# A change to a kernel

A Trainium2 kernel in raw Bass. Each change is traced through the code before it is run; then its result is given, and at the end why.

## The inputs

From the reference program:

~~~python
kernel_name = 'mk_conv_preact_d2_conv_nhwc768_r4_8ce5f4'
~~~

The reference program's inputs, by name, type and shape:

~~~text
x: float32 [1, 16, 16, 192]
L0_conv_w_qkv: float32 [576, 192]
L0_conv_b_qkv: float32 [576]
L0_conv_w_pool_q: float32 [3, 3, 1, 16]
L0_conv_w_pool_k: float32 [3, 3, 1, 16]
L0_conv_w_pool_v: float32 [3, 3, 1, 16]
L0_conv_g_q: float32 [16]
L0_conv_b_q: float32 [16]
L0_conv_g_k: float32 [16]
L0_conv_b_k: float32 [16]
L0_conv_g_v: float32 [16]
L0_conv_b_v: float32 [16]
L0_conv_rel_pos_h: float32 [127, 16]
L0_conv_rel_pos_w: float32 [127, 16]
L0_conv_w_proj: float32 [192, 192]
L0_conv_b_proj: float32 [192]
L1_conv_qkv_w: float32 [192, 576]
L1_conv_qkv_b: float32 [576]
L1_conv_FacTu_w: float32 [192, 16]
L1_conv_q_facts_w: float32 [16, 16]
L1_conv_v_facts_w: float32 [16, 16]
L1_conv_FacTv_w: float32 [16, 192]
L1_conv_rel_pos_h: float32 [95, 16]
L1_conv_rel_pos_w: float32 [95, 16]
L1_conv_proj_w: float32 [192, 192]
L1_conv_proj_b: float32 [192]
~~~

## The kernel

This version passes the check below. Parts that the changes do not touch are left out, as marked.

~~~python
from contextlib import ExitStack
import concourse.bass as bass
from concourse import mybir
F32 = mybir.dt.float32
F32R = mybir.dt.float32r
ALU = mybir.AluOpType
ACT = mybir.ActivationFunctionType
AXX = mybir.AxisListType.X
SIDE = 16
TOK = SIDE * SIDE
DIM = 192
HEADS = 12
HD = DIM // HEADS
HALF = DIM // 2
GROUP = 6
QT = TOK // 128
HG = HEADS // 4
PAIRS = HEADS // 2
PARITY = (slice(0, 64), slice(64, 128))
REL = 2 * SIDE - 1
PADDED = SIDE + 2
TAPS = 9
EPS = 1e-5
D_SPLIT = 5
A, B, D, C, E = range(5)
PARTS = {
    A: [(0, 0, 128)],
    B: [(0, DIM, 128)],
    D: [(0, 128, 64), (64, DIM + 128, 64)],
    C: [(0, 2 * DIM, 128)],
    E: [(0, 2 * DIM + 128, 64)],
# ... lines 32 to 38 stand in the diff
MASK = 63
GRP0 = 65
NVEC = GRP0 + HALF
def q_place(h):
    return (A, h) if h < 8 else (D, h - 8)
def k_place(h):
    return (B, h) if h < 8 else (D, h - 4)
def attention_blocks(nc, x_t, w_qkv0, w_qkv1, consts, hots, vectors, neg_hot, rel, lora, biases, v_bias1, w_proj, w_proj_q, out_t):
    with ExitStack() as ctx:
        def sb(name, shape, dt=F32):
            return ctx.enter_context(nc.sbuf_tensor(name, shape, dt))
        def sem(name):
            return ctx.enter_context(nc.semaphore(name))
# ... lines 52 to 63 left out
        w0 = sb("w0", [HALF, 2, 3 * DIM])
        w1 = sb("w1", [HALF, 2, 3 * DIM])
        cst = sb("cst", [128, NCST])
        vec = sb("vec", [128, NVEC])
# ... lines 68 to 73 left out
        rel_w = sb("rel_w", [128, 4, SIDE, 32], F32R)
        lo_w = sb("lo_w", [16, 2 * DIM + 32])
        add_w = sb("add_w", [HALF + 1, 2, 2, HALF])
        lo_t = sb("lo_t", [16, 2, DIM])
# ... lines 78 to 89 stand in the diff
        rstd = sb("rstd", [128, 5, TOK])
        nrm = sb("nrm", [128, 5, TOK])
        full = sb("full", [128, 5, TOK])
        hi = sb("hi", [128, 3, TOK], F32R)
# ... lines 94 to 108 left out
        bank = [ctx.enter_context(nc.psum_tensor(f"bank{i}", [128, 512], F32)) for i in range(8)]
        ring = [bank[1], bank[4], bank[6], bank[0]]
        key_banks = [bank[2], bank[3], bank[2], bank[3]] * 2 + [bank[2], bank[3], bank[4], bank[0]]
        pick_banks = {(0, 0): (bank[6], bank[0]), (0, 1): (bank[2],), (0, 2): (bank[5], bank[5]),
                      (1, 0): (bank[6], bank[0]), (1, 1): (bank[5], bank[3]), (1, 2): (bank[5], bank[5])}
        mt_ps = bank[2][0:66, 0:TOK]
        y_ps = [bank[7][0:HALF, 0:TOK], bank[6][0:HALF, 0:TOK]]
        rows_ps = [bank[7][:, 0:DIM], bank[6][:, 0:DIM]]
        o_ps = [bank[i][:, 0:TOK] for i in (5, 1, 5)]
# ... lines 118 to 124 stand in the diff
        centre = cst[:, CEN0:CEN0 + 128]
# ... lines 126 to 131 stand in the diff
        d_bias = sem("d_bias")
        add_set = sem("add_set")
        x_ones = sem("x_ones")
        d_out = sem("d_out")
# ... lines 136 to 141 left out
        qtaps_set = sem("qtaps_set")
        vtaps_set = sem("vtaps_set")
# ... lines 144 to 147 left out
        lora_t = sem("lora_t")
        lora_c = sem("lora_c")
        lora_w = sem("lora_w")
        w1_set = sem("w1_set")
        padded = sem("padded")
# ... lines 153 to 158 stand in the diff
        logged = sem("logged")
        rstd_set = sem("rstd_set")
        scaled = sem("scaled")
        full_set = sem("full_set")
# ... lines 163 to 185 left out
        o_copied = sems("o_copied")
        summed = sems("summed")
        s_logged, s_rec = sems("s_logged"), sems("s_rec")
        normed = sems("normed")
        y_done = sems("y_done")
        x_set = sem("x_set")
        out_ready = sems("out_ready")
        order0 = [A, B, C, D, E]
        order1 = [A, B, D]
        cen_order = [A, B, D, C, E]
        n_cen = {t: i + 1 for i, t in enumerate(cen_order)}
        place3 = {A: 0, B: 1, D: 2}
        n_padded = {t: i + 1 for i, t in enumerate(order0)}
        def unit_rel_dst(g, r, low):
            return r2[64 * r + 32 * low:64 * r + 32 * low + 32, 2 * g:2 * g + 2, :]
        pick_order = [[(0, 0), (1, 0), (0, 1), (2, 0), (2, 1)],
                      [(0, 0), (0, 1), (1, 0), (1, 1), (2, 0), (2, 1)]]
        def n_picked(b, g, n):
            return pick_order[b].index((g, n)) + 1
        def n_moved_k(b, g):
            return sum((k, 1) in pick_order[b] for k in range(g + 1))
        def ring_bank(g, n):
            return ring[(6 * g + n) % 4]
        def unit_rel_src(g, r):
            return ring_bank(g, r)[0:32, :].rearrange("p (n j) -> p j n", j=2)
        lora_ps = [bank[i][0:HALF, 0:2 * DIM].rearrange("p (t n) -> p t n", t=2) for i in (3, 5)]
        block = ctx.enter_context(nc.Block())
        @block.sync
        def _(sp):
            sp.dma_start(xs[0][0:HALF], x_t.rearrange("(t p) n -> p t n", p=HALF)).then_inc(d_x, 16)
            sp.dma_start(w0[:, :, 0:2 * DIM], w_qkv0.rearrange("(t p) n -> p t n", p=HALF)[:, :, 0:2 * DIM]).then_inc(d_w0, 16)
            sp.dma_start(w0[:, :, 2 * DIM:], w_qkv0.rearrange("(t p) n -> p t n", p=HALF)[:, :, 2 * DIM:]).then_inc(d_w0, 16)
# ... lines 218 to 221 left out
            sp.wait_ge(full_set, n_cen[A])
            sp.wait_ge(mx_zeroed, 3)
            for h in range(8):
                sp.dma_start(q_res[32 * (h % 4):32 * (h % 4) + HD, h // 4, :], full[HD * h:HD * h + HD, A, :]).then_inc(q_own, 16)
            sp.wait_ge(lo_set[0], 2)
            for j in range(2):
                t, i = k_place(4 + 2 * j)
                for k, part in enumerate((hi, lo, hi, lo)):
# ... lines 230 to 236 left out
        def _(pool):
            pool.memset(warm[:], 0.0).then_inc(warm_set, 1)
            pool.memset(pad[:], 0.0).then_inc(zeroed, 1)
# ... lines 240 to 251 left out
            pool.wait_ge(d_cst, 16)
# ... lines 253 to 258 left out
            def windows(b):
                for k in (2 * b, 2 * b + 1):
                    row = relt_s[:, k, 0:1]
                    src = bass.AP(row.tensor, row.offset, [list(row.ap[0]), [1, SIDE], [1, SIDE]])
                    first = 16 * (k % 2)
                    pool.tensor_scalar(rel_w[:, k, :, first:first + 16], src, HD ** 0.5, None, ALU.mult).then_inc(rel_set, 1)
            windows(0)
            def convolve_pool(t, s, first, taps_before, sums_before):
                r = ROWS[t]
                acc = conv_p[0:r, s, :]
                for i, k in enumerate(range(first, TAPS)):
                    src = pad[0:r, t, k // 3:k // 3 + SIDE, k % 3:k % 3 + SIDE]
                    w = vec[0:r, TAP0 + 9 * t + k:TAP0 + 9 * t + k + 1]
                    if i == 0:
                        pool.tensor_scalar(acc.rearrange("p (a c) -> p a c", a=SIDE), src, w, None, ALU.mult).then_inc(p_sum, 1)
                    else:
# ... lines 275 to 277 left out
                        pool.tensor_scalar(tap.rearrange("p (a c) -> p a c", a=SIDE), src, w, None, ALU.mult).then_inc(p_tap, 1)
# ... lines 279 to 282 left out
            pool.wait_ge(padded, n_padded[D])
            convolve_pool(D, 0, D_SPLIT, 0, 0)
            pool.wait_ge(padded, n_padded[E])
            pool.wait_ge(p_sum, TAPS - D_SPLIT)
            convolve_pool(E, 1, 0, TAPS - D_SPLIT - 1, TAPS - D_SPLIT)
            pool.wait_ge(p_sum, 2 * TAPS - D_SPLIT)
            windows(1)
        @block.scalar
        def _(act):
            act.preload_act_table_set("natural_log_exp_and_others")
            act.dma_start(vec[:], vectors).then_inc(d_vec, 16)
            act.dma_start(cst[:], consts).then_inc(d_cst, 16)
# ... lines 295 to 298 left out
            def group_rstd(b):
# ... lines 300 to 302 left out
                act.activation(grstd[:], glog[:], ACT.Exp, scale=-0.5).then_inc(gn_rstd[b], 1)
            def tile_stats(t):
                r, n = ROWS[t], n_cen[t]
                act.wait_ge(centred, n)
                act.activation(sq[0:r, t, :], cen_ps[t][0:r], ACT.Square).then_inc(squared, 1)
            def tile_rstd(t):
                r, n = ROWS[t], n_cen[t]
                act.wait_ge(varied, n)
                act.activation(lnl[0:r, t, :], var_ps[t][0:r], ACT.Ln, bias=vec[0:r, MASK + 1:MASK + 2]).then_inc(logged, 1)
                act.wait_ge(logged, n)
                act.activation(rstd[0:r, t, :], lnl[0:r, t, :], ACT.Exp, scale=-0.5).then_inc(rstd_set, 1)
            def move_q(b, g):
                act.wait_ge(picked[b], n_picked(b, g, 0))
                act.activation(q2[:, 2 * g:2 * g + 2, :], pick_banks[b, g][0][:, :].rearrange("p (j n) -> p j n", j=2),
                               ACT.Copy).then_inc(moved_q[b], 1)
            def move_k(b, g):
                act.wait_ge(picked[b], n_picked(b, g, 1))
                act.activation(k2[:, 2 * g:2 * g + 2, :], pick_banks[b, g][1][:, :].rearrange("p (j n) -> p j n", j=2),
                               ACT.Copy).then_inc(moved_k[b], 1)
            def rel_high(b, g, r):
                act.wait_ge(rel_done[b], 2 * g + r + 1)
                act.activation(unit_rel_dst(g, r, 0), unit_rel_src(g, r), ACT.Copy).then_inc(rel_h[b], 1)
            def copy_maxima(b, g):
# ... lines 326 to 328 left out
                act.activation(mt[0:66, g, :], mt_ps, ACT.Copy).then_inc(max_c[b], 1)
            def exponentials(b, h):
                act.wait_ge(keyed[b], h + 1)
                act.activation(pt[:, h, :, :], key_banks[h][:, :].rearrange("p (k n) -> p k n", k=QT),
                               ACT.Exp, scale=HD ** -0.5).then_inc(exped[b], 1)
            def o_copy(b, g):
                act.wait_ge(weighed[b], g + 1)
                act.activation(os_[:, g, :], o_ps[g], ACT.Copy).then_inc(o_copied[b], 1)
            def group_tail(b, g):
# ... lines 338 to 340 left out
                act.activation(srec[:, g, :], slog[:, g, :], ACT.Exp, scale=-1.0).then_inc(s_rec[b], 1)
            def first_stage(b, between={}):
                move_q(b, 0)
                if 0 in between:
                    between[0]()
                rel_high(b, 0, 0)
                rel_high(b, 0, 1)
                move_k(b, 0)
            def stage(b, s, between={}):
                g = s - 1
                rel_high(b, s, 0)
                copy_maxima(b, g)
                rel_high(b, s, 1)
                if 0 in between:
                    between[0]()
                exponentials(b, 4 * g)
                exponentials(b, 4 * g + 1)
                if g >= 1:
                    o_copy(b, g - 1)
                if 1 in between:
                    between[1]()
                exponentials(b, 4 * g + 2)
                if 2 in between:
                    between[2]()
                exponentials(b, 4 * g + 3)
                if 3 in between:
                    between[3]()
            def last_stage(b):
# ... lines 369 to 371 left out
                if b == 0:
                    tile_rstd(E)
# ... lines 374 to 377 left out
                    v_to_tokens_e()
                exponentials(b, 4 * (HG - 1) + 3)
                group_tail(b, HG - 2)
                group_tail(b, HG - 1)
# ... lines 382 to 392 stand in the diff
                t = order0[i]
                r = ROWS[t]
                act.wait_ge(projected[0], i + 1)
                act.wait_ge(d_vec, 16)
# ... lines 397 to 406 stand in the diff
            def v_to_tokens_e():
                act.wait_ge(v_turned, 2)
                act.wait_ge(ones_set, 1)
# ... lines 410 to 438 stand in the diff
                act.wait_ge(gn_stat[1], t + 1)
                act.activation(xs[1][0:HALF, t, :], y_ps[t], ACT.Copy).then_inc(x_set, 1)
            group_rstd(1)
            def high1(t):
                i = order1.index(t)
                act.wait_ge(projected[1], i + 1)
                act.activation(hi[:, place3[t], :], qkv1_ps[i], ACT.Identity,
                               bias=vec[:, BQKV1 + place3[t]:BQKV1 + place3[t] + 1]).then_inc(hi_set[1], 1)
            high1(A)
            high1(B)
            first_stage(1)
            move_q(1, 1)
            move_k(1, 1)
            high1(D)
            stage(1, 1, {0: lambda: move_q(1, 2)})
            stage(1, 2)
            last_stage(1)
            act.wait_ge(y_done[1], 2)
            act.activation(rows_out[:, 1, :], rows_ps[1], ACT.Copy).then_inc(out_ready[1], 1)
        @block.vector
        def _(dve):
            def stream(b, t):
                return xs[0][0:HALF, t, :] if b == 0 else y_ps[t]
            def group_norm_in(b):
# ... lines 463 to 472 left out
                dve.tensor_tensor(sums[:], mom[:, :, 0], mom[:, :, 0], ALU.mult).then_inc(gn_in[b], 1)
            def group_norm_out(b):
# ... lines 475 to 477 left out
                dve.tensor_tensor(gvar[:], gmean[:], gmean[:], ALU.mult).then_inc(gn_msq[b], 1)
# ... lines 479 to 482 left out
                for t in range(2):
                    if b == 1:
                        dve.wait_ge(x_set, t + 1)
                    dve.tensor_scalar(xn[:, t, :], stream(b, t), gmean[:, t:t + 1], grstd[:, t:t + 1],
                                      ALU.subtract, ALU.mult).then_inc(xn_set[b], 1)
            def normalise(t):
                r, n = ROWS[t], n_cen[t]
                dve.wait_ge(rstd_set, n)
                dve.tensor_tensor(nrm[0:r, t, :], cen_ps[t][0:r], rstd[0:r, t, :], ALU.mult).then_inc(scaled, 1)
                dve.wait_ge(scaled, n)
                dve.tensor_scalar(full[0:r, t, :], nrm[0:r, t, :], vec[0:r, LNG0 + t:LNG0 + t + 1],
                                  vec[0:r, LNB0 + t:LNB0 + t + 1], ALU.mult, ALU.add).then_inc(full_set, 1)
# ... lines 495 to 507 left out
            def o_norm(b, g):
# ... lines 509 to 511 left out
                scaled_o = dve.tensor_tensor(on[:, g, :], o_ps[g] if g == HG - 1 else os_[:, g, :], srec[:, g, :], ALU.mult)
# ... lines 513 to 519 left out
            def stage(b, s, between={}):
                rel_low(b, s, 0)
                if 2 in between:
                    between[2]()
                rel_low(b, s, 1)
                if 0 in between:
                    between[0]()
                maximum(b, 4 * s)
                maximum(b, 4 * s + 1)
                if 1 in between:
                    between[1]()
                maximum(b, 4 * s + 2)
                maximum(b, 4 * s + 3)
            for i in range(2):
                dve.memset(xs[i][HALF:HALF + 1], 1.0).then_inc(x_ones, 1)
            group_norm_in(0)
            group_norm_out(0)
# ... lines 537 to 544 stand in the diff
            dve.scalar_tensor_tensor(out=relt_s[:].rearrange("p a b -> p (a b)"),
                                     in0=relt_hi[:].bitcast(F32).rearrange("p a b -> p (a b)"),
                                     scalar=vec[:, MASK:MASK + 1],
                                     in1=relt[:].rearrange("p a b -> p (a b)"),
                                     op0=ALU.mult, op1=ALU.add).then_inc(rel_split, 1)
            def taps(t, first, last):
                s = (B, D).index(t)
                dst = conv[:, s, :].rearrange("p (a c) -> p a c", a=SIDE)
                for k in range(first, last):
                    src = pad[:, t, k // 3:k // 3 + SIDE, k % 3:k % 3 + SIDE]
                    w = vec[:, TAP0 + 9 * t + k:TAP0 + 9 * t + k + 1]
                    if k == 0:
                        dve.wait_ge(padded, n_padded[t])
                        dve.tensor_scalar(dst, src, w, None, ALU.mult).then_inc(conv_step[s], 1)
                    else:
                        dve.wait_ge(conv_step[s], k)
                        dve.scalar_tensor_tensor(out=dst, in0=src, scalar=w, in1=dst, op0=ALU.mult,
                                                 op1=ALU.add).then_inc(conv_step[s], 1)
            def add_lora(k):
                dve.wait_ge(d_w1, 16)
                dve.wait_ge(lora_w, k + 1)
                for_w = w1[:, :, 2 * DIM * k:2 * DIM * k + DIM]
                dve.tensor_tensor(for_w, lora_ps[k], for_w, ALU.add).then_inc(w1_set, 1)
            def low(t):
                i = place3[t]
                dve.wait_ge(hi_set[0], i + 1)
                dve.tensor_tensor(lo[:, i, :], full[:, t, :], hi[:, i, :].bitcast(F32), ALU.subtract).then_inc(lo_set[0], 1)
            taps(B, 0, TAPS)
            normalise(A)
            dve.wait_ge(d_nhot, 16)
            dve.tensor_copy(ident_r[:], ident).then_inc(id_set, 1)
            dve.tensor_copy(nhot_r[:], nhot[:].rearrange("p (j n) -> p j n", j=2)).then_inc(id_set, 1)
            low(A)
            taps(D, 0, 3)
            def k_in():
                normalise(B)
                low(B)
            def v_to_tokens():
                dve.wait_ge(ones_set, 1)
                dve.wait_ge(v_turned, 1)
                dve.tensor_copy(va[:, :, 0:8, 0:HD],
                                turn_ps[C][:, 0:QT * HD * 8].rearrange("p (q h c) -> p q h c", q=QT, c=HD)).then_inc(v_set[0], 1)
            k_in()
            stage(0, 0, {0: lambda: taps(D, 3, D_SPLIT)})
            add_lora(0)
            stage(0, 1, {0: lambda: normalise(D), 1: lambda: low(D)})
            normalise(C)
            stage(0, 2, {0: v_to_tokens, 2: lambda: move_k(0, 2)})
            normalise(E)
            o_norm(0, HG - 3)
            o_norm(0, HG - 2)
            o_norm(0, HG - 1)
            group_norm_in(1)
            group_norm_out(1)
            add_lora(1)
            def low1(t):
                i = order1.index(t)
                dve.wait_ge(hi_set[1], i + 1)
                dve.scalar_tensor_tensor(out=lo[:, place3[t], :], in0=qkv1_ps[i],
                                         scalar=vec[:, BQKV1 + place3[t]:BQKV1 + place3[t] + 1],
# ... lines 605 to 612 left out
            low1(A)
            low1(B)
            stage(1, 0)
            low1(D)
            v_in()
            stage(1, 1)
            move_k(1, 2)
            stage(1, 2)
# ... lines 621 to 626 left out
        def _(pe):
            warm_row = warm[:, 0:1]
            warm_again = bass.AP(warm_row.tensor, warm_row.offset, [list(warm_row.ap[0]), [0, 4], [1, 128]])
            def warm_up(n, to=bank[6]):
                for _ in range(n):
                    pe.matmul(to[:, :], warm[:], warm_again, start=True, stop=True)
            def group_sums(b):
                pe.wait_ge(gn_in[b], 1)
                if b == 0:
                    pe.wait_ge(d_vec, 16)
                pe.matmul(group_ps[:, 0:4], group_avg, mom[:].rearrange("p t k -> p (t k)"), start=True, stop=False)
                pe.matmul(group_ps[:, 1:4:2], group_avg, sums[:], start=False, stop=True).then_inc(gn_sum[b], 1)
            def project(b, i, t, w):
                for n, (p, col, width) in enumerate(PARTS[t]):
                    for k in range(2):
                        if i == 0:
                            pe.wait_ge(xn_set[b], k + 1)
                            if b == 1:
                                pe.wait_ge(w1_set, 1)
                        mm = pe.matmul((qkv_ps if b == 0 else qkv1_ps)[i][p:p + width, :], w[:, k, col:col + width], xn[:, k, :],
# ... lines 647 to 662 stand in the diff
                pe.matmul(var_ps[t][0:r, :], average[0:r, 0:r], sq[0:r, t, :], start=True, stop=True).then_inc(varied, 1)
            def centre_tile(t):
# ... lines 665 to 674 stand in the diff
                else:
                    pe.wait_ge(p_sum, 2 * TAPS - D_SPLIT)
                    pe.wait_ge(v_set[0], 1)
                    parts = [conv_p[0:64, 1, :]]
                for n, part in enumerate(parts):
                    mm = pe.matmul(cen_ps[t][0:r], centre[0:r, 0:r], part, start=(n == 0), stop=(n == len(parts) - 1))
                mm.then_inc(centred, 1)
            def turn(t):
                r = ROWS[t]
                pe.wait_ge(full_set, n_cen[t])
                for q in range(QT):
                    mm = pe.transpose(turn_ps[t][:, q * r:(q + 1) * r], full[0:r, t, q * 128:(q + 1) * 128],
                                      ident[0:r, 0:r])
                mm.then_inc(v_turned, 1)
            def ring_free(b, g, n):
                if n < 4:
                    g, n = g - 1, n + 2
                else:
                    n -= 4
                if g < 0:
                    if n >= 4:
                        pe.wait_ge((moved_q, moved_k)[n - 4][b], 1)
                elif n < 2:
                    pe.wait_ge(rel_l[b], 2 * g + n + 1)
                else:
                    pe.wait_ge(maxed[b], 4 * g + n - 1)
            def pick_unit(b, g, n):
                place, v = ((q_place, 0), (k_place, 2))[n]
                if (b, g) != (1, 1):
                    pe.wait_ge(lo_set[b], 3 if g == 2 else n + 1)
                    pe.wait_ge(picks_set, 8)
                if g == 2:
                    if b == 0:
                        pe.wait_ge(full_set, n_cen[D])
                    if b == 1 and n == 0:
                        pe.wait_ge(moved_q[b], 2)
                    if n == 1:
                        pe.wait_ge(moved_q[b], 3)
                for j in range(2):
                    t, i = place(4 * g + 2 * j)
                    dst = pick_banks[b, g][n][:, j * TOK:(j + 1) * TOK]
                    pe.matmul(dst, pick[:, v, i:i + 2, :], hi[:, place3[t], :], start=True, stop=False)
                    mm = pe.matmul(dst, pick[:, v + 1, i:i + 2, :], lo[:, place3[t], :], start=False, stop=True)
                mm.then_inc(picked[b], 1)
            def rel_units(b, g):
# ... lines 720 to 722 left out
                ring_free(b, g, 0)
                ring_free(b, g, 1)
                if b == 0 and g == 0:
                    pe.wait_ge(padded, 5)
                heads = [q2[rows, 2 * g:2 * g + 2, :].rearrange("p j (y x) -> p y x j", x=SIDE) for rows in PARITY]
                out = [ring_bank(g, r)[:, :].rearrange("p (y x j) -> p y x j", j=2, x=SIDE) for r in range(2)]
                for y in range(SIDE):
                    for r, rows in enumerate(PARITY):
                        pe.matmul(out[r][0:32, y], rel_w[rows, 2 * b, SIDE - 1 - y, :], heads[r][:, y],
                                  start=(y == 0), stop=False, skip_group_check=True)
                for x in range(SIDE):
                    for r, rows in enumerate(PARITY):
                        mm = pe.matmul(out[r][0:32, :, x], rel_w[rows, 2 * b + 1, SIDE - 1 - x, :], heads[r][:, :, x],
                                       start=False, stop=True, skip_group_check=True)
                        if x == SIDE - 1:
                            mm.then_inc(rel_done[b], 1)
            def score_pair(b, g, j):
                pair = 2 * g + j
                if j == 0:
                    pe.wait_ge(rel_l[b], 2 * g + 2)
                    if (g, 1) in pick_order[b]:
# ... lines 744 to 749 left out
                for q in range(QT):
                    cols = slice(q * 128, q * 128 + 128)
                    for part in range(2):
                        for r, rows in enumerate(PARITY):
                            mm = pe.matmul(ring_bank(g, 2 + 2 * j + r)[:, q * TOK:(q + 1) * TOK], (q2, r2)[part][rows, pair, cols],
                                           hot2[rows, :] if part else k2[rows, pair, :], start=(part == 0), stop=(part == 1))
                            if q == QT - 1 and part == 1:
                                mm.then_inc(scored[b], 1)
            def turn_maxima(b, g):
# ... lines 759 to 766 left out
                for q in range(QT):
                    mm = pe.matmul(mt_ps[:, q * 128:(q + 1) * 128], mx[:, g, q, :], ident_r[:],
                                   start=True, stop=True)
                mm.then_inc(max_t[b], 1)
            def pair_by_key(b, g, j):
# ... lines 772 to 778 left out
                for k in range(QT):
                    cols = slice(k * 128, k * 128 + 128)
                    for part in range(3):
                        for r, rows in enumerate(PARITY):
                            weights = (k2[rows, pair, cols], hot2[rows, cols], nhot_r[rows, j, :])[part]
                            moving = (q2[rows, pair, :], r2[rows, pair, :], mt[rows, g, :])[part]
                            mm = pe.matmul(key_banks[h + r][:, k * TOK:(k + 1) * TOK], weights, moving,
                                           start=(part == 0), stop=(part == 2))
                            if k == QT - 1 and part == 2:
                                mm.then_inc(keyed[b], 1)
            def weigh(b, g):
# ... lines 790 to 795 left out
                for k in range(QT):
                    for j in range(4):
                        mm = pe.matmul(o_ps[g][32 * j:32 * j + 32, :], va[:, k, 4 * g + j, :], pt[:, 4 * g + j, k, :],
                                       start=(k == 0), stop=(k == QT - 1), skip_group_check=True)
                mm.then_inc(weighed[b], 1)
# ... lines 801 to 804 left out
            def onto_y(b, t, weights, moving, stop=False):
                mm = pe.matmul(y_ps[t], weights, moving, start=first_y[b][t], stop=stop, skip_group_check=True)
                first_y[b][t] = False
                return mm
            def out_project(b, g, t):
                pe.wait_ge(normed[b], g + 1)
                pe.wait_ge(d_wp, 16)
                if b == 0:
                    mm = onto_y(b, t, wp[:, b, g, t * HALF:(t + 1) * HALF], on[:, g, :], stop=(g == HG - 1))
                else:
                    mm = pe.matmul(rows_ps[t], on[:, g, t * 128:(t + 1) * 128], wp[:, b, g, :], start=False,
                                   stop=(g == HG - 1), skip_group_check=True)
                if g == HG - 1:
                    mm.then_inc(y_done[b], 1)
            def q_project(t):
# ... lines 820 to 822 left out
                onto_y(0, t, wpq[:, t * HALF:(t + 1) * HALF], full[0:64, D, :])
            def direct_sums(b, g):
                pe.wait_ge(exped[b], 4 * g + 4)
                pe.wait_ge(zeroed, 3)
                for k in range(QT):
                    for j in range(4):
                        mm = pe.matmul(sum_ps[g][32 * j:32 * j + 32, :], ones[:, 0:32], pt[:, 4 * g + j, k, :],
                                       start=(k == 0), stop=(k == QT - 1), skip_group_check=True)
                mm.then_inc(summed[b], 1)
            def first_stage(b, between={}):
                pick_unit(b, 0, 0)
                if 0 in between:
                    between[0]()
                rel_units(b, 0)
                if b == 0:
                    pick_unit(0, 1, 0)
                pick_unit(b, 0, 1)
                if 1 in between:
                    between[1]()
                score_pair(b, 0, 0)
                score_pair(b, 0, 1)
                if 2 in between:
                    between[2]()
            def stage(b, s, between={}):
                g = s - 1
                rel_units(b, s)
                if 0 in between:
                    between[0]()
                turn_maxima(b, g)
                if 1 in between:
                    between[1]()
                pair_by_key(b, g, 0)
                if 2 in between:
                    between[2]()
                score_pair(b, s, 0)
                score_pair(b, s, 1)
                if 3 in between:
                    between[3]()
                pair_by_key(b, g, 1)
                if 4 in between:
                    between[4]()
                if g >= 1:
                    spread_sums(b, g - 1)
                if 5 in between:
                    between[5]()
            def add_input(b, t):
# ... lines 869 to 881 left out
                else:
                    for n in range(2):
                        pe.matmul(rows_ps[t][:, n * HALF:(n + 1) * HALF], xs[b][:, n, t * 128:(t + 1) * 128],
                                  add_w[:, b, n, :], start=(n == 0), stop=False, skip_group_check=True)
            def last_stage(b):
# ... lines 887 to 890 left out
                if b == 0:
                    variance(E)
# ... lines 893 to 897 left out
                if b == 0:
                    turn(E)
# ... lines 900 to 910 left out
            def lora_first():
                pe.wait_ge(d_lora, 16)
                for k in range(2):
                    mm = pe.matmul(bank[5][0:16, k * DIM:(k + 1) * DIM], lo_w[:, 2 * DIM + 16 * k:2 * DIM + 16 * k + 16],
                                   lo_w[:, 0:DIM], start=True, stop=True)
                mm.then_inc(lora_t, 1)
# ... lines 917 to 923 stand in the diff
                mm.then_inc(lora_w, 1)
            pe.wait_ge(warm_set, 1)
            warm_up(8)
            group_sums(0)
            warm_up(5)
# ... lines 929 to 955 stand in the diff
            group_sums(1)
            lora_second(1)
            warm_up(3, bank[2])
            project(1, 0, A, w1)
            project(1, 1, B, w1)
            def project_v(q):
                pe.wait_ge(w1_set, 2)
                for k in range(2):
                    mm = pe.matmul(v_ps[:, q * DIM:(q + 1) * DIM], xn[:, k, q * 128:(q + 1) * 128],
                                   w1[:, k, 2 * DIM:3 * DIM], start=(k == 0), stop=(k == 1))
                if q == 1:
                    mm.then_inc(v_proj, 1)
            project_v(0)
            def second_picks():
                pick_unit(1, 1, 0)
                pick_unit(1, 1, 1)
                warm_up(1, bank[2])
            def last_q():
                pick_unit(1, 2, 0)
            def last_k():
                pick_unit(1, 2, 1)
                add_input(1, 0)
            first_stage(1, {0: lambda: project_v(1), 1: second_picks, 2: lambda: project(1, 2, D, w1)})
            stage(1, 1, {1: last_q, 4: last_k})
            stage(1, 2, {1: lambda: weigh(1, 0)})
            last_stage(1)
def shape_constants(np):
    cst = np.zeros((128, NCST), np.float32)
    r = np.arange(128)
    same = (r[:, None] // HD == r[None, :] // HD).astype(np.float32) / HD
    cst[:, ID0:ID0 + 128] = np.eye(128, dtype=np.float32)
    cst[:, CEN0:CEN0 + 128] = np.eye(128, dtype=np.float32) - same
    cst[:, AVG0:AVG0 + 128] = same
    c = np.arange(HALF)
# ... lines 990 to 995 stand in the diff
        for first in range(0, 128, 32):
            hots[first + k] = t // SIDE == k
            hots[first + SIDE + k] = t % SIDE == k
    hot = np.zeros((128, 2, 128), np.float32)
    for j in range(2):
        hot[j, j] = hot[64 + j, j] = -1.0
    return cst, hots, hot.reshape(128, 256), vec
def kernel(**inputs):
    import numpy as np
    import concourse.bacc as bacc
    from concourse.bass_utils import run_bass_kernel_spmd
    a = {k: np.asarray(v) for k, v in inputs.items()}
    cst, hots, hot, vec = shape_constants(np)
    kind = {A: "q", B: "k", C: "v", E: "v"}
    for t, parts in PARTS.items():
        for n, (p, col, width) in enumerate(parts):
            name = "qk"[n] if t == D else kind[t]
            rep = width // HD
            taps = a[f"L0_conv_w_pool_{name}"].reshape(TAPS, HD)
            vec[p:p + width, TAP0 + 9 * t:TAP0 + 9 * t + TAPS] = np.tile(taps.T, (rep, 1))
            vec[p:p + width, BQKV0 + t] = a["L0_conv_b_qkv"][col:col + width]
            vec[p:p + width, LNG0 + t] = np.tile(a[f"L0_conv_g_{name}"], rep)
            vec[p:p + width, LNB0 + t] = np.tile(a[f"L0_conv_b_{name}"], rep)
            if t in (A, B, D):
                vec[p:p + width, BQKV1 + {A: 0, B: 1, D: 2}[t]] = a["L1_conv_qkv_b"][col:col + width]
    vec[:, MASK] = -(np.arange(128) % 2)
    vec[:, MASK + 1] = EPS
    rel = np.zeros((128, 4, REL), np.float32)
    for k, name in enumerate(("L0_conv_rel_pos_h", "L0_conv_rel_pos_w", "L1_conv_rel_pos_h", "L1_conv_rel_pos_w")):
        rel[:, k] = np.tile(np.repeat(a[name][REL - 1::-1].T, 4, axis=0), (2, 1))
    lora = np.concatenate([a["L1_conv_FacTu_w"].T, a["L1_conv_FacTv_w"], a["L1_conv_q_facts_w"], a["L1_conv_v_facts_w"]], 1)
    biases = np.zeros((1, 2 * DIM), np.float32)
    biases[0, :DIM], biases[0, DIM:] = a["L0_conv_b_proj"], a["L1_conv_proj_b"]
    w_proj = np.zeros((HG, 4, 32, 2, DIM), np.float32)
# ... lines 1030 to 1034 left out
    arrays = {
        "x_t": a["x"].reshape(TOK, DIM).T, "w_qkv0": a["L0_conv_w_qkv"].T, "w_qkv1": a["L1_conv_qkv_w"],
        "consts": cst, "hots": hots, "vectors": vec, "neg_hot": hot, "rel": rel, "lora": lora, "biases": biases,
        "v_bias1": np.broadcast_to(a["L1_conv_qkv_b"][2 * DIM:], (128, DIM)),
        "w_proj": w_proj, "w_proj_q": w_proj_q,
    }
    arrays = {k: np.ascontiguousarray(v) for k, v in arrays.items()}
# ... lines 1042 to 1047 left out
    return np.ascontiguousarray(y).reshape(1, SIDE, SIDE, DIM)
~~~

## The check

Each version is built for the chip and then run in the instruction-level simulator with its race detector on. The run must end, and the outputs must be finite and agree with the reference within bounds. A version can fail by a data race, a semaphore race, a deadlock, NaN or inf, wrong values, a read of memory that it has not written, or a refusal by the build. The simulator fills memory that was never written with NaN and refuses most reads of bytes that still belong to an earlier tile.

## Change 1, to the kernel above

~~~diff
--- before.py
+++ after.py
@@ -32,7 +32,9 @@
 }
 ROWS = {A: 128, B: 128, D: 128, C: 128, E: 64}
 ID0, CEN0, AVG0, SUM0 = 0, 128, 256, 384
-NCST = SUM0 + 128
+STACK0, STACKC0 = SUM0 + 128, SUM0 + 192
+NCST = STACKC0 + 64
+ROUNDS = (TAPS + 1) // 2
 TAP0 = 0
 BQKV0, LNG0, LNB0 = 45, 50, 55
 BQKV1 = 60
@@ -78,12 +80,13 @@
         vb1 = sb("vb1", [128, DIM])
         wp = sb("wp", [128, 2, HG, DIM])
         wpq = sb("wpq", [64, DIM])
-        taps_m = sb("taps_m", [128, 2, TAPS, 128])
+        taps_m = sb("taps_m", [128, 2, TAPS, 64])
         pick = sb("pick", [128, 4, 8, 64], F32R)
         warm = sb("warm", [128, 128], mybir.dt.bfloat16)
         pad = sb("pad", [128, 5, PADDED, PADDED])
         conv = sb("conv", [128, 2, TOK])
         conv_p = sb("conv_p", [128, 2, TOK])
+        conv_q = sb("conv_q", [128, 2, TOK])
         tap_p = sb("tap_p", [128, 2, TOK])
         sq = sb("sq", [128, 5, TOK])
         lnl = sb("lnl", [128, 5, TOK])
@@ -118,7 +121,8 @@
         sum_ps = [bank[i][:, 0:TOK] for i in (5, 1, 3)]
         qkv_ps = [bank[i][:, 0:TOK] for i in range(5)]
         qkv1_ps = [bank[i][:, 0:TOK] for i in (0, 3, 2)]
-        cen_ps = {t: bank[i][:, 0:TOK] for t, i in ((A, 0), (B, 5), (D, 5), (C, 7), (E, 7))}
+        cen_ps = {t: bank[i][:, 0:TOK] for t, i in ((A, 0), (B, 3), (D, 5), (C, 7), (E, 7))}
+        acc_ps = {A: (bank[6], bank[7]), C: (bank[5], bank[7])}
         var_ps = {t: bank[i][:, c:c + TOK] for t, i, c in ((A, 1, 0), (B, 1, 0), (D, 5, TOK), (C, 7, TOK), (E, 7, TOK))}
         turn_ps, group_ps, v_ps = {C: bank[7], E: bank[7]}, bank[4][0:HALF], bank[7]
         ident = cst[:, ID0:ID0 + 128]
@@ -126,6 +130,8 @@
         average = cst[:, AVG0:AVG0 + 128]
         group_avg = vec[0:HALF, GRP0:GRP0 + HALF]
         sum_sel = cst[:, SUM0:SUM0 + 128]
+        ident_stack = cst[:, STACK0:STACK0 + 64]
+        centre_stack = cst[:, STACKC0:STACKC0 + 64]
         d_x, d_w0, d_cst, d_vec, d_w1 = map(sem, ("d_x", "d_w0", "d_cst", "d_vec", "d_w1"))
         d_nhot, d_rel, d_lora, d_vb, d_wp, d_wpq = map(sem, ("d_nhot", "d_rel", "d_lora", "d_vb", "d_wp", "d_wpq"))
         d_hot = sem("d_hot")
@@ -153,6 +159,8 @@
         conv_step = [sem("conv_step_k"), sem("conv_step_d")]
         p_tap = sem("p_tap")
         p_sum = sem("p_sum")
+        convolved = sem("convolved")
+        halves_out = sem("halves_out")
         centred = sem("centred")
         squared = sem("squared")
         varied = sem("varied")
@@ -382,11 +390,10 @@
             def copy_lora():
                 act.wait_ge(lora_t, 1)
                 act.activation(lo_t[:], bank[5][0:16, 0:2 * DIM].rearrange("p (k n) -> p k n", k=2), ACT.Copy).then_inc(lora_c, 1)
-            def set_picks():
+            def set_picks(*versions):
                 act.wait_ge(zeroed, 2)
-                act.wait_ge(d_cst, 16)
                 idv = ident.rearrange("p (i c) -> p i c", i=8)
-                for v, copies in ((0, (0, 1)), (1, (2, 3)), (2, (0, 2)), (3, (1, 3))):
+                for v, copies in versions:
                     for k in copies:
                         act.activation(pick[:, v, :, k:64:4], idv, ACT.Copy).then_inc(picks_set, 1)
             def pad_tile(i):
@@ -397,10 +404,15 @@
                 act.activation(pad[0:r, t, 1:1 + SIDE, 1:1 + SIDE],
                                qkv_ps[i][0:r].rearrange("p (a c) -> p a c", a=SIDE), ACT.Identity,
                                bias=vec[0:r, BQKV0 + t:BQKV0 + t + 1]).then_inc(padded, 1)
-            def v_tap_matrices(first, last):
-                for k in range(first, last):
-                    act.activation(taps_m[:, 1, k, :], centre, ACT.Copy,
-                                   scale=vec[:, TAP0 + 9 * C + k:TAP0 + 9 * C + k + 1]).then_inc(vtaps_set, 1)
+            def q_tap_matrices():
+                act.wait_ge(d_cst, 16)
+                for k in range(TAPS):
+                    act.activation(taps_m[:, 0, k, :], ident_stack, ACT.Copy,
+                                   scale=vec[:, TAP0 + 9 * A + k:TAP0 + 9 * A + k + 1]).then_inc(qtaps_set, 1)
+            def halves(t):
+                for r in range(2):
+                    act.wait_ge(convolved, 2 * (A, C).index(t) + r + 1)
+                    act.activation(conv_q[:, r, :], acc_ps[t][r][:, 0:TOK], ACT.Copy).then_inc(halves_out, 1)
             def high(t):
                 act.wait_ge(full_set, n_cen[t])
                 act.activation(hi[:, place3[t], :], full[:, t, :], ACT.Copy).then_inc(hi_set[0], 1)
@@ -410,29 +422,33 @@
                 act.activation(va[:, :, 8:12, 0:HD],
                                turn_ps[E][:, 0:QT * HD * 4].rearrange("p (q h c) -> p q h c", q=QT, c=HD), ACT.Copy).then_inc(v_set[0], 1)
             group_rstd(0)
+            act.wait_ge(d_vec, 16)
+            q_tap_matrices()
             act.wait_ge(zeroed, 1)
             pad_tile(0)
             pad_tile(1)
-            set_picks()
-            v_tap_matrices(0, 5)
+            set_picks((0, (0, 1)), (1, (2, 3)))
+            halves(A)
+            set_picks((2, (0, 2)))
+            pad_tile(2)
             tile_stats(A)
-            v_tap_matrices(5, 7)
+            pad_tile(3)
             tile_rstd(A)
-            v_tap_matrices(7, TAPS)
+            pad_tile(4)
             copy_lora()
-            pad_tile(2)
-            pad_tile(3)
+            set_picks((3, (1, 3)))
+            tile_stats(B)
             high(A)
-            tile_stats(B)
-            pad_tile(4)
             tile_rstd(B)
             first_stage(0, {0: lambda: high(B)})
             move_q(0, 1)
+            halves(C)
             tile_stats(D)
+            tile_stats(C)
             def d_and_c():
-                high(D)
-                tile_stats(C)
-            stage(0, 1, {0: lambda: tile_rstd(D), 1: d_and_c, 2: lambda: move_q(0, 2), 3: lambda: tile_rstd(C)})
+                tile_rstd(D)
+                tile_rstd(C)
+            stage(0, 1, {0: d_and_c, 1: lambda: high(D), 2: lambda: move_q(0, 2)})
             stage(0, 2, {3: lambda: tile_stats(E)})
             last_stage(0)
             for t in range(2):
@@ -537,8 +553,8 @@
             dve.wait_ge(d_cst, 16)
             dve.wait_ge(d_vec, 16)
             for k in range(TAPS):
-                dve.tensor_scalar(taps_m[:, 0, k, :], centre, vec[:, TAP0 + 9 * A + k:TAP0 + 9 * A + k + 1], None,
-                                  ALU.mult).then_inc(qtaps_set, 1)
+                dve.tensor_scalar(taps_m[:, 1, k, :], ident_stack, vec[:, TAP0 + 9 * C + k:TAP0 + 9 * C + k + 1], None,
+                                  ALU.mult).then_inc(vtaps_set, 1)
             dve.wait_ge(d_rel, 16)
             dve.tensor_copy(relt_hi[:], relt[:]).then_inc(rel_hi, 1)
             dve.wait_ge(rel_hi, 1)
@@ -647,16 +663,24 @@
                                        start=(k == 0), stop=(k == 1))
                 mm.then_inc(projected[b], 1)
             def convolve(t, v, first, last):
-                r = ROWS[t]
                 if first == 0:
-                    pe.wait_ge(padded, order0.index(t) + 1)
-                for k in range(first, last):
+                    pe.wait_ge(padded, n_padded[t])
+                    if t == C:
+                        pe.wait_ge(halves_out, 2)
+                for k in range(2 * first, min(2 * last, TAPS)):
                     pe.wait_ge(vtaps_set if v else qtaps_set, k + 1)
-                    mm = pe.matmul(cen_ps[t][0:r, :], taps_m[:, v, k, 0:r],
-                                   pad[:, t, k // 3:k // 3 + SIDE, k % 3:k % 3 + SIDE],
-                                   start=(k == 0), stop=(k == TAPS - 1))
-                    if k == TAPS - 1:
-                        mm.then_inc(centred, 1)
+                    out = PARITY[k % 2]
+                    for r, rows in enumerate(PARITY):
+                        mm = pe.matmul(acc_ps[t][r][out, 0:TOK], taps_m[rows, v, k, :],
+                                       pad[rows, t, k // 3:k // 3 + SIDE, k % 3:k % 3 + SIDE],
+                                       start=(k < 2), stop=(k >= TAPS - 2), skip_group_check=True)
+                        if k == TAPS - 1:
+                            mm.then_inc(convolved, 1)
+            def centre_halves(t):
+                for r, rows in enumerate(PARITY):
+                    pe.wait_ge(halves_out, 2 * (A, C).index(t) + r + 1)
+                    mm = pe.matmul(cen_ps[t][rows], centre_stack, conv_q[:, r, :], start=True, stop=True)
+                mm.then_inc(centred, 1)
             def variance(t):
                 r = ROWS[t]
                 pe.wait_ge(squared, n_cen[t])
@@ -665,10 +689,10 @@
                 r = ROWS[t]
                 if t == B:
                     pe.wait_ge(conv_step[0], TAPS)
-                    pe.wait_ge(lora_c, 1)
+                    pe.wait_ge(padded, n_padded[D])
                     parts = [conv[:, 0, :]]
                 elif t == D:
-                    pe.wait_ge(full_set, n_cen[B])
+                    pe.wait_ge(halves_out, 3)
                     pe.wait_ge(conv_step[1], D_SPLIT)
                     pe.wait_ge(p_sum, TAPS - D_SPLIT)
                     parts = [conv[:, 1, :], conv_p[:, 0, :]]
@@ -917,7 +941,7 @@
             def lora_second(k):
                 pe.wait_ge(lora_c, 1)
                 if k == 0:
-                    pe.wait_ge(padded, n_padded[D])
+                    pe.wait_ge(full_set, n_cen[B])
                 for t in range(2):
                     mm = pe.matmul(lora_ps[k][:, t, :], lo_t[:, k, t * HALF:(t + 1) * HALF], lo_w[:, DIM:2 * DIM],
                                    start=True, stop=True)
@@ -929,27 +953,32 @@
             pe.wait_ge(d_w0, 32)
             project(0, 0, A, w0)
             project(0, 1, B, w0)
-            convolve(A, 0, 0, TAPS)
+            convolve(A, 0, 0, ROUNDS)
+            project(0, 2, C, w0)
             lora_first()
+            centre_halves(A)
+            project(0, 3, D, w0)
             variance(A)
-            project(0, 2, C, w0)
-            project(0, 3, D, w0)
+            project(0, 4, E, w0)
+            convolve(C, 1, 0, 2)
             centre_tile(B)
-            project(0, 4, E, w0)
+            convolve(C, 1, 2, 3)
             variance(B)
             def c_first():
-                convolve(C, 1, 2, 4)
+                convolve(C, 1, 3, ROUNDS)
                 lora_second(0)
+            def d_and_c():
+                centre_tile(D)
+                centre_halves(C)
             def turn_c():
                 turn(C)
                 warm_up(2, bank[6])
             def q_and_c():
                 pick_unit(0, 2, 0)
-                variance(C)
                 ring_free(0, 2, 0)
                 warm_up(1, bank[1])
-            first_stage(0, {0: lambda: convolve(C, 1, 0, 2), 1: c_first, 2: lambda: centre_tile(D)})
-            stage(0, 1, {0: lambda: variance(D), 1: lambda: convolve(C, 1, 4, 6), 3: lambda: convolve(C, 1, 6, TAPS), 4: q_and_c})
+            first_stage(0, {1: c_first, 2: d_and_c})
+            stage(0, 1, {0: lambda: variance(D), 1: lambda: variance(C), 4: q_and_c})
             stage(0, 2, {1: lambda: pick_unit(0, 2, 1), 2: turn_c, 3: lambda: weigh(0, 0), 5: lambda: centre_tile(E)})
             last_stage(0)
             warm_up(5, bank[2])
@@ -990,6 +1019,8 @@
     vec = np.zeros((128, NVEC), np.float32)
     vec[:HALF, GRP0:GRP0 + HALF] = (c[:, None] // GROUP == c[None, :] // GROUP) / np.float32(GROUP)
     cst[:, SUM0:SUM0 + 128] = r[:, None] == r[None, :] // 32 * 32 + HD
+    cst[:, STACK0:STACK0 + 64] = np.tile(cst[:64, ID0:ID0 + 64], (2, 1))
+    cst[:, STACKC0:STACKC0 + 64] = np.tile(cst[:64, CEN0:CEN0 + 64], (2, 1))
     t = np.arange(TOK)
     hots = np.zeros((128, TOK), np.float32)
     for k in range(SIDE):
~~~

### Trace

1. The diff in order.
   - Constants: STACK0=512, STACKC0=576, NCST=640, ROUNDS=5.
   - Buffers: `taps_m` narrows to 64 columns and `conv_q` [128,2,256] is new.
   - PSUM: `cen_ps[B]` moves from bank 5 to bank 3. `acc_ps` is new, with A on banks 6 and 7 and C on banks 5 and 7.
   - Views `ident_stack` and `centre_stack`; semaphores `convolved` and `halves_out`.
   - ACT: `set_picks` is split, `q_tap_matrices` and `halves` are new, and the order of `pad_tile`, `copy_lora` and the stats changes.
   - DVE: builds the v tap matrices instead of the q ones.
   - PE: `convolve` is rewritten with row and column tiles and `centre_halves` is new. The waits of `centre_tile` and `lora_second` change, and so does the issue order.
   - Host: fills the two stacks.

2. Space. `taps_m` goes from 2*9*128*4 = 9216 B to 4608 B, `conv_q` adds 2048 B and `cst` adds 512 B. The net is 2048 B less, so space closes.

3. Arithmetic of the new convolution. `ident_stack[64+i, c]` is 1 where i==c, so `taps_m[rows, v, k, :]` maps channel half r onto 64 outputs.
   - Trip k=0 writes partitions 0:64 of banks `acc_ps[t][0]` and `acc_ps[t][1]`. Trip k=1 writes 64:128. Trip k=4 adds to 0:64. k=7 and k=8 stop the odd and even groups.
   - `centre_stack` stacks the 64x64 centring block twice, so a 128-row contraction adds the even and odd taps and centres them. HD=16 divides 64.
   - The values close.

4. Do the start flags clear a neighbour group? `start=(k < 2)` at k=1 touches partitions 64:128 only. The Trainium skill's PSUM page puts the cleared bits in the bank and the written quadrants, so the even group in 0:64 keeps its bits. The same page warns of different row tiles writing one bank. Here row tile r writes only `acc_ps[t][r]`, a separate bank per r, so that closes.

5. Operand legality and first writes. The stationary is [64,64], the moving operand is 64 partitions by 256 elements, and the outputs start at 0 or 64. `ident_stack` is read by ACT after `act.wait_ge(d_cst, 16)` and `d_vec`, and by DVE after its own two waits. `set_picks` lost its `d_cst` wait, but `q_tap_matrices` runs earlier on ACT with that wait. `picks_set` still reaches 2+2+2+2 = 8. `centre_stack` is in `cst`; PE reads it after `halves_out`, which follows the `d_cst` wait on ACT. All close.

6. Tile A through the pipe. PE waits `padded` 1 and `qtaps_set` 1..9. At k=8 `convolved` becomes 1, then 2. ACT's `halves(A)` waits 1 and 2 and gives `halves_out` 1 and 2. `centre_halves(A)` waits 1 and 2 and writes bank 0. The bank 0 projection was read by `pad_tile(0)`, ordered by `padded` ≥ 1. Banks 6 and 7 are not bank 0, so the early write after `halves_out` 1 is harmless. Closes.

7. Bank 3. The D projection is in `qkv_ps[3]`, read by `pad_tile(3)`, which makes `padded` 4. `centre_tile(B)` waits `padded` ≥ `n_padded[D]` = 4. `lora_second(0)` also writes bank 3 and waits `full_set` ≥ 2, after `normalise(B)` has read `cen_ps[B]`. Closes.

8. Bank 5. Who reads it after `lora_first`? PE writes `bank[5][0:16, k * DIM:(k + 1) * DIM]` and increments `lora_t`. ACT reads `bank[5][0:16, 0:2 * DIM]` in `copy_lora`. The next PE write of bank 5 is `convolve(C, 1, 0, 2)`, k=0, r=0: `acc_ps[C][0][0:64, 0:256]`, with start set. Is it ordered behind that read?
   - Its waits are `padded` ≥ 3, `halves_out` ≥ 2 and `vtaps_set` ≥ 1.
   - ACT order is `halves(A)`, `set_picks`, `pad_tile(2)` (padded 3), `tile_stats(A)`, `pad_tile(3)`, `tile_rstd(A)`, `pad_tile(4)`, `copy_lora`. Both ACT conditions are met well before `copy_lora`.
   - `vtaps_set` comes from DVE after `d_cst` and `d_vec`; nothing there follows `lora_c`.
   - The earlier PE waits are `halves_out` 1, 2 in `centre_halves(A)` and `squared` 1 in `variance(A)`. All precede `copy_lora` too. `project(0, 4, E, w0)` has no wait for i=4.

9. The step 8 question does not close. `pad_tile(4)` waits `projected` 5, which PE's `project(0,4,E)` gives right before `convolve(C,1,0,2)`. ACT must then pad a tile before it copies bank 5, while PE needs nothing more from ACT. `pe.wait_ge(lora_c, 1)` was removed from `centre_tile(B)`. The remaining one, in `lora_second`, comes after taps 0..8 of C. PE therefore overwrites partitions 0:16, columns 0:256 of bank 5 with no order against the ACT read. That is a data race, and it would likely spoil `lo_t` too.

10. Bank 7 in C. ACT `halves(C)` reads bank 5 (r=0, `halves_out` 3), then bank 7 (r=1, `halves_out` 4). PE `centre_halves(C)` at r=0 waits only `halves_out` ≥ 3, then writes `cen_ps[C][0:64]`, which is bank 7 columns 0:256. Does another wait cover r=1's read? `centre_tile(D)` before it waits `halves_out` 3, `conv_step[1]` 5 and `p_sum` 4, and none of these follows that read. So a second unordered pair exists, a PE write against an ACT read of the same bytes. For A the centred bank is separate, so only C has it.

11. `conv_q` reuse. `halves(C)` waits `convolved` 3, which PE gives after `centre_halves(A)`; the Trainium skill's tensor engine page states that matmuls complete in program order. Closes. `centre_tile(D)` writes bank 5 after `halves_out` 3, after ACT's read of it. Closes.

12. Deadlock. `tile_rstd(A)` needs `variance(A)`, issued before project E. `halves(C)` comes after `move_q(0,1)`, whose pick is issued in PE's first stage. `lora_second(0)` needs `full_set` 2, whose `tile_rstd(B)` precedes ACT's first stage. `tile_stats(C)` needs `centred` 4, given by `d_and_c` before `stage(0,1)`. `tile_rstd(C)` needs `variance(C)`, issued before `pair_by_key`. No cycle appears in the printed lines.

13. Weighing. The bank 5 overwrite ahead of `copy_lora` is met first; no semaphore orders it on any schedule. The bank 7 overwrite in `centre_halves(C)` comes second. Wrong values could follow, but with the detector on the expected first report is a data race on PSUM between PE and ACT.

Verdict before the run: it fails with a data race (chance of passing: 3 in 100).

### Result

The version failed with a data race.

~~~text
PsumBankConflict: PSUM bank conflict (core 0): Activation READ(bank5) and the earlier PE WRITE(bank5) both use PSUM bank 5, partitions 0-31, and nothing orders them: the earlier instruction is PE instruction #60 and engine Activation is only synchronized with PE instructions through #50.
Prior Instruction I-740 :  PE Matmult wait:S[vtaps_set]>=5 out=[dt.float32@bank5_set:[[512, 64], [1, 256]]] in=[dt.float32@pad_set+991:[[1620, 64], [18, 16], [1, 16]], dt.float32@taps_m_set+832:[[1152, 64], [1, 64]]] start_tensor_calc=False stop_tensor_calc=False tile_size=(64, 64) tile_position=(0, 0) 
Current Instruction I-225 : ACT Activation wait:S[lora_t]>=1 out=[dt.float32@lo_t_set:[[384, 16], [1, 384]]] in=[dt.float32@bank5_set:[[512, 16], [1, 384]], 0, 1, 0] func=ActivationFunctionType.Copy  update:S[lora_c]++1
~~~

## Trying a fix

Steps 8 and 9 found it: I-740 is tap k=4 of `convolve(C, ...)` (`vtaps_set` >= 5), I-225 is `copy_lora`, whose engine knows PE only through #50, not #60. PE needs `lora_c` before tap 0. Step 10's bank 7 pair needs `halves_out` 4 before `centre_halves(C)` writes.

~~~diff
--- before.py
+++ after.py
@@ -668,4 +668,5 @@
                     if t == C:
                         pe.wait_ge(halves_out, 2)
+                        pe.wait_ge(lora_c, 1)
                 for k in range(2 * first, min(2 * last, TAPS)):
                     pe.wait_ge(vtaps_set if v else qtaps_set, k + 1)
@@ -679,5 +680,5 @@
             def centre_halves(t):
                 for r, rows in enumerate(PARITY):
-                    pe.wait_ge(halves_out, 2 * (A, C).index(t) + r + 1)
+                    pe.wait_ge(halves_out, 2 * (A, C).index(t) + 2)
                     mm = pe.matmul(cen_ps[t][rows], centre_stack, conv_q[:, r, :], start=True, stop=True)
                 mm.then_inc(centred, 1)
~~~

PE now starts tile C only after ACT has read bank 5, and centres a tile only after both halves are copied. `copy_lora` needs `lora_first`, `variance(A)` and `project(0, 4, E, w0)`, all issued earlier, so no cycle forms. `halves(C)` needs nothing from `centre_halves(C)`. Counts and space stay the same. The remaining risk is another bank conflict, hidden by this first report or resting on a left-out wait. Chance of passing: 85 in 100.

The patched version passed the check.

The run confirms that the patched version ends with right values and no race; it was not run on a chip. The `lora_c` wait cures the bank 5 fault. No run tested the `halves_out` hunk alone. For A it orders more than needed: centring of the first half can no longer overlap the copy of the second. `centre_tile(D)` waiting `halves_out` 4 would cover C and spare A.

## Why change 1 failed

The rule, in the message and on the Trainium skill's PSUM page, is that two engines on one bank and quadrant must be ordered. In the original kernel B was centred into bank 5, and `pe.wait_ge(lora_c, 1)` in `centre_tile` protected the copy. A chip could be harmed: the starting tap k=0 can overwrite part of the data that `lo_t` needs before ACT reads it, and an overlap in time also raises `PSUM_COLLISION`.

The trace in hindsight. The verdict before the run was right. Steps 8 and 9 decided it: they named the bank, the two engines, `copy_lora` and the removed wait. The trace followed the k=0 write where the run reported a later tap; both are unordered. Step 10's second pair, ACT's read of bank 7 against `centre_halves(C)`, holds in the printed lines, but no run shows it alone: the patched version mends both pairs at once. Step 12's claim of no cycle rests partly on left-out waits; the patched version, which adds waits and keeps the issue order, ran to its end.

To carry over. When a change gives a PSUM bank to a new accumulator and drops a wait because the old user moved away, list every earlier read or write by another engine on the same bank and quadrants, and find the wait, or the chain of waits, that holds the new first write behind each.
